# A change to a kernel

A Trainium2 kernel in raw Bass. Each change is traced through the code before it is run; then its result is given, and at the end why.

## The inputs

From the reference program:

~~~python
kernel_name = 'mk_rec_standalone_d1_rec_r8_13c186'
_drawn_inputs = setup_inputs
def setup_inputs(seed: int=0):
    np.random.seed(seed)
    _w = jnp.asarray
    def _rec_inputs():
        import jax
        import jax.numpy as jnp
        _rk = jax.random.key(seed)
        r_x = jax.random.randint(jax.random.fold_in(_rk, 1), (512, 26, 8), 0, 125000, jnp.int32)
        return r_x
    r_x = _rec_inputs()
    def _L0_rec_setup():
        import jax, jax.numpy as jnp
        import numpy as np
        V = 125000
        D = 64
        F = 26
        L = 8
        B = 512
        IN_DIM = F * D
        HIDDENS = (1024, 1024, 512)
        key = jax.random.key(seed)
        ks = jax.random.split(key, 4 + 4 * len(HIDDENS))
        inp = {}
        inp['x'] = jax.random.randint(ks[0], (B, F, L), 0, V, dtype=jnp.int64)
        inp['emb_table'] = jax.random.normal(ks[1], (V, D), dtype=jnp.float32) * 0.01
        ki = 2
        for i, h in enumerate(HIDDENS):
            inp[f'w1_{i}'] = jax.random.normal(ks[ki], (IN_DIM, h), dtype=jnp.float32) * 0.02
            inp[f'b1_{i}'] = jnp.zeros((h,), dtype=jnp.float32)
            inp[f'w2_{i}'] = jax.random.normal(ks[ki + 1], (h, IN_DIM), dtype=jnp.float32) * 0.02
            inp[f'b2_{i}'] = jnp.zeros((IN_DIM,), dtype=jnp.float32)
            ki += 2
        inp['lin_w'] = jax.random.normal(ks[ki], (IN_DIM, 1), dtype=jnp.float32) * 0.02
        inp['lin_b'] = jnp.zeros((1,), dtype=jnp.float32)
        return inp
    _L0_rec_all = _L0_rec_setup()
    _L0_rec_in = {k: v for k, v in _L0_rec_all.items() if k in ('emb_table', 'w1_0', 'b1_0', 'w2_0', 'b2_0', 'w1_1', 'b1_1', 'w2_1', 'b2_1', 'w1_2', 'b1_2', 'w2_2', 'b2_2', 'lin_w', 'lin_b')}
    del _L0_rec_all
    return {'r_x': r_x, 'L0_rec_emb_table': _L0_rec_in['emb_table'], 'L0_rec_w1_0': _L0_rec_in['w1_0'], 'L0_rec_b1_0': _L0_rec_in['b1_0'], 'L0_rec_w2_0': _L0_rec_in['w2_0'], 'L0_rec_b2_0': _L0_rec_in['b2_0'], 'L0_rec_w1_1': _L0_rec_in['w1_1'], 'L0_rec_b1_1': _L0_rec_in['b1_1'], 'L0_rec_w2_1': _L0_rec_in['w2_1'], 'L0_rec_b2_1': _L0_rec_in['b2_1'], 'L0_rec_w1_2': _L0_rec_in['w1_2'], 'L0_rec_b1_2': _L0_rec_in['b1_2'], 'L0_rec_w2_2': _L0_rec_in['w2_2'], 'L0_rec_b2_2': _L0_rec_in['b2_2'], 'L0_rec_lin_w': _L0_rec_in['lin_w'], 'L0_rec_lin_b': _L0_rec_in['lin_b']}
def setup_inputs(seed=0):
    import zlib
    import numpy as np
    out = dict(_drawn_inputs(seed))
    spreads = {'L0_rec_b1_0': (0.0, 0.8),
     'L0_rec_b2_0': (0.0, 0.429),
     'L0_rec_b1_1': (0.0, 0.8),
     'L0_rec_b2_1': (0.0, 0.8),
     'L0_rec_b1_2': (0.0, 2.0),
     'L0_rec_b2_2': (0.0, 2.0)}
    factors = {'L0_rec_emb_table': 8.0,
     'L0_rec_w1_0': 8.0,
     'L0_rec_w2_0': 8.0,
     'L0_rec_w1_1': 8.0,
     'L0_rec_w1_2': 6.874,
     'L0_rec_w2_2': 3.453}
    for name, (base, spread) in spreads.items():
        noise = np.random.default_rng([zlib.crc32(name.encode()), seed]).standard_normal(out[name].shape)
        drawn = base * np.exp(spread * noise) if base else spread * noise
        out[name] = jnp.asarray(drawn.astype(out[name].dtype))
    for name, factor in factors.items():
        out[name] = (out[name] * factor).astype(out[name].dtype)
    return out
~~~

## The kernel

This version passes the check below. Lines that stand in the diff are not repeated here, as marked.

~~~python
from contextlib import ExitStack
import concourse.bass as bass
from concourse import mybir
F32 = mybir.dt.float32
I32 = mybir.dt.int32
ALU = mybir.AluOpType
ACT = mybir.ActivationFunctionType
AX = mybir.AxisListType
P = 128
BATCH, FIELDS, LOOKUPS, DIM = 512, 26, 8, 64
IN_DIM = FIELDS * DIM
HIDDENS = (1024, 1024, 512)
LAYERS = len(HIDDENS)
FC = IN_DIM // P
FPC = P // DIM
HC = [h // P for h in HIDDENS]
QUADS = 4
# ... lines 18 to 34 stand in the diff
        self.first, self.width, self.base, self.chunks = first, width, base, chunks
class Tile:
# ... lines 37 to 47 stand in the diff
        quads = QUADS // self.side
        if quads > 1:
            return [Block(s * QUAD, QUAD, s * QCHUNKS, QCHUNKS) for s in range(quads)]
        return [Block(0, 2 * P, 0, 2), Block(2 * P, QUAD - 2 * P, 2, 1)]
    def rests(self):
        quads = QUADS // self.side
        return [(j, s * QUAD + QCHUNKS * P) for j in range(self.side) for s in range(quads)]
    def order(self, blocks, chunks):
        share = chunks // self.side
        return [(j * share + block.base + i, u) for u, block in enumerate(blocks)
                for j in range(self.side) for i in range(block.chunks)]
    def h_order(self, n):
        return self.order(self.h_blocks(n), HC[n])
# ... lines 61 to 91 stand in the diff
        self.columns = ALL[t].columns
        self.after = 0
def lay_out_chunks():
    chunks, held, at = [], [0] * RING, 0
    index = 0
    for tile in ALL:
        if tile.last:
            at = 0
        for k in range(FC):
            limit = LAST_RING if tile.last else RING
            if at + tile.columns > limit:
                at = 0
            chunk = Chunk(tile.t, k, at, index)
            chunk.after = max(held[at:at + tile.columns])
            for c in range(at, at + tile.columns):
                held[c] = len(chunks) + 1
# ... lines 108 to 151 stand in the diff
        def sem(name):
            return ctx.enter_context(nc.semaphore(name))
# ... lines 154 to 171 stand in the diff
            area = slot - SLOTS
            if area < RING // AREA:
                return rows[:, area * AREA * DIM:area * AREA * DIM + width]
            at = area - RING // AREA
            if at < 2:
                return w2[0][:, at, 0:width]
            at -= 2
            return w2[0][:, 2 + at // 3, at % 3 * 512:at % 3 * 512 + width]
# ... lines 180 to 193 stand in the diff
        bags_turned = sem("bags_turned")
        bags_copied = sem("bags_copied")
        bank_done = sem("bank_done")
        bank_copied = sem("bank_copied")
# ... lines 198 to 204 stand in the diff
        block = ctx.enter_context(nc.Block())
        @block.sync
        def _(sp):
            sp.dma_start(idx_all[:, 0:LOADED_FIRST], idx_d[:, 0:LOADED_FIRST]).then_inc(first_idx_in, 16)
# ... lines 209 to 230 stand in the diff
        @block.gpsimd
# ... lines 232 to 238 stand in the diff
                for g in range(chunk.columns):
                    nc.gpsimd.indirect_dma_start(
                        rows[:, (chunk.begin + g) * DIM:(chunk.begin + g + 1) * DIM], None, table_d,
                        bass.IndirectOffsetOnAxis(ap=idx_all[:, chunk.index + g:chunk.index + g + 1], axis=0),
                    ).then_inc(rows_in[at % LANDINGS], 16)
        @block.vector
        def _(dve):
            def add_rows(t, k):
                at = t * FC + k
                chunk = CHUNKS[at]
                dve.wait_ge(rows_in[at % LANDINGS], landed(at))
                if t and k == 0:
                    dve.wait_ge(bags_turned, bag_units_before(t))
                gathered = rows[:, chunk.begin * DIM:(chunk.begin + chunk.columns) * DIM]
                nc.vector.tensor_reduce(
# ... lines 254 to 333 stand in the diff
                nc.scalar.activation(y[:, 0:m], lin_ps[0:1, 0:m], ACT.Sigmoid,
                                     bias=lin_b[0:1, 0:1]).then_inc(y_ready, 1)
                if not tile.last:
                    act.wait_ge(y_ready, t + 1)
                    act.dma_start(out_d[:, FIRST_ROW[t]:FIRST_ROW[t] + m], y[:, 0:m]).then_inc(stored, 16)
# ... lines 339 to 464 stand in the diff
    import numpy as np
    import concourse.bacc as bacc
    from concourse.bass_utils import run_bass_kernel_spmd
    def given(name):
        return np.ascontiguousarray(inputs["L0_rec_" + name])
    x = np.asarray(inputs["r_x"])
    def by_partition(tile):
        part = x[FIRST_ROW[tile.t]:FIRST_ROW[tile.t] + tile.m]
        part = part.reshape(tile.m, FIELDS, tile.side, tile.lookups).transpose(2, 0, 1, 3)
        return part.reshape(P, FIELDS * tile.lookups)
    idx = np.ascontiguousarray(np.concatenate([by_partition(tile) for tile in ALL], axis=1))
    consts = np.zeros((P, CONSTS), np.float32)
    consts[:, IDENT:IDENT + P] = np.eye(P)
    consts[:, HALVES:HALVES + P // 2] = np.tile(np.eye(P // 2), (2, 1))
    consts[:, QUARTERS:QUARTERS + P // 4] = np.tile(np.eye(P // 4), (4, 1))
    def on_partitions(a):
        return a.reshape(-1, P).T
    params = np.ascontiguousarray(np.concatenate(
        [on_partitions(given(f"b1_{n}")) for n in range(3)] + [on_partitions(given(f"b2_{n}")) for n in range(3)]
        + [on_partitions(given("lin_w"))], axis=1))
    def quads(w):
        rows = w.shape[0]
# ... lines 487 to 493 stand in the diff
        arrays[f"w2_{n}"] = quads(given(f"w2_{n}"))
    nc = bacc.Bacc("TRN2", target_bir_lowering=False, num_devices=1)
# ... lines 496 to 502 stand in the diff
~~~

## The check

Each version is built for the chip and then run in the instruction-level simulator with its race detector on. The run must end, and the outputs must be finite and agree with the reference within bounds. A version can fail by a data race, a semaphore race, a deadlock, NaN or inf, wrong values, a read of memory that it has not written, or a refusal by the build. The simulator fills memory that was never written with NaN and refuses most reads of bytes that still belong to an earlier tile.

## Change 1, to the kernel above

~~~diff
--- before.py
+++ after.py
@@ -18,17 +18,18 @@
 QCHUNKS = FC // QUADS
 REST = P // QUADS
 QUAD = QCHUNKS * P + REST
-TILES = [128, 128, 128, 64, 32, 32]
+TILES = [32, 128, 128, 128, 64, 32]
 LAST = len(TILES) - 1
 FIRST_ROW = [sum(TILES[:t]) for t in range(len(TILES))]
-REDUCED_AFTER = [[1] * 6, [1] * 6, [2] * 6, [2] * 6, [1] * 6, [0] * 6]
-EARLY = [0] + [sum(r) for r in REDUCED_AFTER[:-1]]
-BAG_UNITS = [[4, 4, 4, 1]] * 5 + [[4, 4, 4, 1]]
-RING, LAST_RING = 80, 32
+ASIDE = {(128, 64): [1, 2, 2, 2, 2], (64, 32): [1, 2, 3, 2, 2]}
+REDUCED = {(32, 128): [0, 1, 1, 0], (128, 128): [0, 2, 2, 1], (128, 64): [1, 4, 4, 1], (64, 32): [1, 5, 4, 1]}
+REDUCED_IN = [REDUCED[pair] for pair in zip(TILES, TILES[1:])] + [[0] * 4]
+REDUCED_BEFORE = [0] + [sum(r) for r in REDUCED_IN[:-1]]
+BAG_UNITS = [4, 4, 4, 1]
+RING, LAST_RING = 64, 32
 AREA = 16
 LOADED_FIRST = 2 * FPC * LOOKUPS
-SLOTS = 6
-SLABS = LAYERS * FC
+SLOTS = 7
 HEAD = 2
 class Block:
     def __init__(self, first, width, base, chunks):
@@ -37,11 +38,16 @@
     def __init__(self, t):
         self.t, self.m = t, TILES[t]
         self.side = P // self.m
+        self.small = self.side > 1
         self.lookups = LOOKUPS // self.side
         self.columns = FPC * self.lookups
         self.last = t == LAST
+        self.aside = sum(ASIDE.get((TILES[t - 1], self.m), [])) if t else 0
+        self.bag_units = [1] * FC if self.small else BAG_UNITS
     def h_blocks(self, n):
         share = HIDDENS[n] // self.side
+        if self.small and n == 0:
+            return [Block(0, share, 0, share // P)]
         width = max(P, share // 2)
         return [Block(at, width, at // P, width // P) for at in range(0, share, width)]
     def f_blocks(self):
@@ -61,31 +67,51 @@
     def f_order(self):
         return self.order(self.f_blocks(), FC - 1) + [(FC - 1, len(self.f_blocks()))]
     def bag_order(self):
-        units = BAG_UNITS[self.t]
-        return list(enumerate(u for u, count in enumerate(units) for _ in range(count)))
-    def slabs(self):
-        return [(n, k) for n in range(LAYERS) for k, _ in (self.f_order() if n else self.bag_order())]
-    def h_bankwise(self, n):
-        return {1: 3, 2: 1, 4: 4}[self.side]
-    def f_bankwise(self, n):
-        return HC[n] // 2 if self.side == 4 else 4
+        return list(enumerate(u for u, count in enumerate(self.bag_units) for _ in range(count)))
+    def blocks_of(self, p):
+        return self.f_blocks() if p % 2 else self.h_blocks(p // 2)
+    def order_of(self, p):
+        if p % 2:
+            return self.h_order(p // 2)
+        return self.f_order() if p else self.bag_order()
+    def bankwise(self, p):
+        if p % 2:
+            return HC[p // 2] // 2 if self.side == 4 else 4
+        return {1: 3, 2: 1, 4: 4 if p else 1}[self.side]
+    def head(self, p):
+        return HEAD if p and len(self.blocks_of(p - 1)) > 1 else 0
+    def steps(self, p):
+        count, blocks = len(self.order_of(p)), len(self.blocks_of(p))
+        begin, head, whole = (0 if p else self.aside), self.head(p), count - self.bankwise(p)
+        return ([(at, 0) for at in range(begin, head)]
+                + [(at, s) for at in range(begin, whole) for s in range(1 if at < head else 0, blocks)]
+                + [(at, s) for s in range(blocks) for at in range(max(begin, whole), count) if s or at >= head])
+    def turns_at(self, p):
+        whole = len(self.order_of(p)) - self.bankwise(p)
+        return self.steps(p).index((whole + (self.bankwise(p) - 1) // 2, 1)) if len(self.blocks_of(p)) > 1 else None
+    def aside_at(self, p):
+        counts = [] if self.last or not ALL[self.t + 1].aside else ASIDE[self.m, TILES[self.t + 1]]
+        if not p or not counts or not counts[p - 1]:
+            return {}, {}
+        done, count = sum(counts[:p - 1]), counts[p - 1]
+        begin, end = self.head(p), len(self.steps(p)) - 2
+        if self.turns_at(p) is not None:
+            end = min(end, self.turns_at(p))
+        turned = {begin + (end - begin) * 2 * i // (2 * count): done + i for i in range(count)}
+        multiplied = {begin + (end - begin) * (2 * i + 1) // (2 * count) + 1: done + i for i in range(count)}
+        return turned, multiplied
 ALL = [Tile(t) for t in range(len(TILES))]
-def units_before(t, n=0, features=False):
-    at = 0
-    for tile in ALL[:t]:
-        at += sum(len(tile.h_blocks(i)) + len(tile.f_blocks()) + 1 for i in range(LAYERS))
-    tile = ALL[t]
-    at += sum(len(tile.h_blocks(i)) + len(tile.f_blocks()) + 1 for i in range(n))
-    return at + (len(tile.h_blocks(n)) if features else 0)
-def banks_before(t, n=0, features=False):
-    at = 0
-    for tile in ALL[:t]:
-        at += sum(len(tile.h_blocks(i)) + len(tile.f_blocks()) for i in range(LAYERS))
-    tile = ALL[t]
-    at += sum(len(tile.h_blocks(i)) + len(tile.f_blocks()) for i in range(n))
-    return at + (len(tile.h_blocks(n)) if features else 0)
+def units_before(t, p=0):
+    def of(tile, q):
+        return len(tile.blocks_of(q)) + q % 2
+    return sum(of(tile, q) for tile in ALL[:t] for q in range(2 * LAYERS)) + sum(of(ALL[t], q) for q in range(p))
+def features_before(t, n=0):
+    return sum(LAYERS * (len(tile.f_blocks()) + 1) for tile in ALL[:t]) + n * (len(ALL[t].f_blocks()) + 1)
+def banks_before(t, p=0):
+    return (sum(len(tile.blocks_of(q)) for tile in ALL[:t] for q in range(2 * LAYERS))
+            + sum(len(ALL[t].blocks_of(q)) for q in range(p)))
 def bag_units_before(t):
-    return sum(len(BAG_UNITS[i]) for i in range(t))
+    return sum(len(tile.bag_units) for tile in ALL[:t])
 class Chunk:
     def __init__(self, t, k, begin, index):
         self.t, self.k, self.begin, self.index = t, k, begin, index
@@ -108,44 +134,51 @@
             chunks.append(chunk)
             at += tile.columns
             index += tile.columns
-    return chunks
-CHUNKS = lay_out_chunks()
+    return chunks, held
+CHUNKS, HELD = lay_out_chunks()
 COLUMNS = sum(c.columns for c in CHUNKS)
 LANDINGS = 20
 def landed(at):
     return sum(16 * CHUNKS[i].columns for i in range(at % LANDINGS, at + 1, LANDINGS))
-def home(tile, i):
-    if not tile.last or i < FC:
-        return i % SLOTS
-    ring = [at % SLOTS for at in range(FC - SLOTS, FC)]
+def lay_out_slabs():
+    uses = []
+    for tile in ALL:
+        for p in range(2 * LAYERS):
+            order, last = tile.order_of(p), len(tile.blocks_of(p)) - 1
+            multiplied = tile.aside_at(p)[1]
+            for i, (at, s) in enumerate(tile.steps(p)):
+                if p % 2 == 0 and s == last:
+                    uses.append((tile.t, p // 2, order[at][0]))
+                if i in multiplied:
+                    uses.append((tile.t + 1, 0, multiplied[i]))
+    return uses
+USES = lay_out_slabs()
+USE = {use: i for i, use in enumerate(USES)}
+def lay_out_homes():
     areas = [SLOTS + a for a in range(RING // AREA)]
     w2 = SLOTS + len(areas)
-    inner = areas[LAST_RING // AREA:] + ring + areas[:LAST_RING // AREA] + [w2, w2 + 1]
-    if i < 2 * FC:
-        return inner[i - FC]
-    return w2 + 2 + i - 2 * FC
-def loads(t, i):
-    slot = home(ALL[t], i)
-    return (sum(home(ALL[b], at) == slot for b in range(t) for at in range(SLABS))
-            + sum(home(ALL[t], at) == slot for at in range(i + 1)))
-def used_before(t, i):
-    slot = home(ALL[t], i)
-    for b in range(t, -1, -1):
-        for at in reversed(range(i if b == t else SLABS)):
-            if home(ALL[b], at) == slot:
-                return b * SLABS + at + 1
-    return 0
+    inner = USE[LAST, 1, ALL[LAST].f_order()[0][0]]
+    ring = [(inner + i) % SLOTS for i in range(SLOTS)]
+    ends = areas[LAST_RING // AREA:] + ring + areas[:LAST_RING // AREA]
+    ends += [w2 + i for i in range(len(USES) - inner - len(ends))]
+    return [i % SLOTS for i in range(inner)] + ends
+HOMES = lay_out_homes()
+def loads(i):
+    return HOMES[:i + 1].count(HOMES[i])
+def used_before(i):
+    return max([at + 1 for at in range(i) if HOMES[at] == HOMES[i]], default=0)
 IDENT, HALVES, QUARTERS = 0, P, P + P // 2
 CONSTS = P + P // 2 + P // 4
 B1 = [0, HC[0], HC[0] + HC[1]]
 B2 = [sum(HC) + FC * n for n in range(3)]
 LIN_W = sum(HC) + 3 * FC
 PARAMS = LIN_W + FC
+BIAS_ROWS = 2 * LAYERS * QUADS
 def of_block(ap, tile, block):
     return ap.rearrange("p (j c) b -> p c j b", j=tile.side)[:, block.base:block.base + block.chunks]
 def by_side(ap, tile, block):
     return ap[:, 0:block.chunks * P].rearrange("p (i j b) -> p i j b", i=block.chunks, j=tile.side)
-def recommender(nc, idx_d, table_d, consts_d, params_d, lin_b_d, w1_d, w2_d, out_d):
+def recommender(nc, idx_d, table_d, consts_d, params_d, biases_d, lin_b_d, w1_d, w2_d, out_d):
     with ExitStack() as ctx:
         def sb(name, shape, dt=F32):
             return ctx.enter_context(nc.sbuf_tensor(name, shape, dt))
@@ -154,18 +187,23 @@
         idx_all = sb("idx_all", [P, COLUMNS], I32)
         rows = sb("rows", [P, RING * DIM])
         bags = sb("bags", [P, FC, P])
-        feat = sb("feat", [P, FC, P])
+        feats = [sb("feat0", [P, FC, P]), sb("feat1", [P, FC, P // 2])]
         hidden = sb("hidden", [P, max(HC), P])
         by_batch = sb("by_batch", [P, QUADS * QUAD])
-        summed = [sb(f"summed{i}", [P, 512]) for i in range(2)]
         consts = sb("consts", [P, CONSTS])
         params = sb("params", [P, PARAMS])
+        biases = sb("biases", [BIAS_ROWS, QUAD])
         lin_b = sb("lin_b", [1, 1])
         y = sb("y", [1, P])
         slots = [sb(f"slot{i}", [P, max(HIDDENS)]) for i in range(SLOTS)]
         w2 = [sb(f"w2_{n}_sb", [P, HC[n], IN_DIM]) for n in range(3)]
         ident = consts[:, IDENT:IDENT + P]
         sums = {2: consts[:, HALVES:HALVES + P // 2], 4: consts[:, QUARTERS:QUARTERS + P // 4]}
+        places = []
+        for tile in ALL:
+            places.append(1 - places[-1] if tile.aside else 0)
+        def feat_of(tile):
+            return feats[places[tile.t]][:, :, 0:tile.m]
         def slab_at(slot, width):
             if slot < SLOTS:
                 return slots[slot][:, 0:width]
@@ -180,14 +218,18 @@
         def bank(name):
             return ctx.enter_context(nc.psum_tensor(name, [P, 512], F32))
         acc = [bank(f"acc{i}") for i in range(QUADS)]
+        first_acc = bank("first_acc")
         turned = [bank(f"turned{i}") for i in range(2)]
         lin_ps = bank("lin_ps")
+        def sum_of(tile, p, s):
+            return first_acc if tile.small and p == 0 else acc[s]
+        def bag_bank(tile, u):
+            return lin_ps if u < tile.aside else turned[u % 2]
         first_idx_in = sem("first_idx_in")
         idx_in = sem("idx_in")
         small_in = sem("small_in")
         w2_in = [sem(f"w2_{n}_in") for n in range(3)]
-        homes = sorted({home(tile, i) for tile in ALL for i in range(SLABS)})
-        slab_in = {slot: sem(f"slab_in{slot}") for slot in homes}
+        slab_in = {slot: sem(f"slab_in{slot}") for slot in sorted(set(HOMES))}
         slabs_used = sem("slabs_used")
         rows_in = [sem(f"rows_in{i}") for i in range(LANDINGS)]
         rows_added = sem("rows_added")
@@ -198,7 +240,6 @@
         unit_turned = sem("unit_turned")
         unit_added = sem("unit_added")
         unit_ready = sem("unit_ready")
-        residual_ready = sem("residual_ready")
         lin_done = sem("lin_done")
         y_ready = sem("y_ready")
         stored = sem("stored")
@@ -209,22 +250,18 @@
             sp.dma_start(idx_all[:, LOADED_FIRST:], idx_d[:, LOADED_FIRST:]).then_inc(idx_in, 16)
             sp.dma_start(consts[:, :], consts_d).then_inc(small_in, 16)
             sp.dma_start(params[:, :], params_d).then_inc(small_in, 16)
+            sp.dma_start(biases[:, :], biases_d).then_inc(small_in, 16)
             sp.dma_start(lin_b[:, :], lin_b_d).then_inc(small_in, 16)
-            def load(tile, i):
-                n, k = tile.slabs()[i]
-                slot = home(tile, i)
-                before = used_before(tile.t, i)
+            for i, (t, n, k) in enumerate(USES):
+                slot, before = HOMES[i], used_before(i)
                 if before:
                     sp.wait_ge(slabs_used, before)
                 if SLOTS <= slot < SLOTS + RING // AREA:
-                    early = slot - SLOTS >= LAST_RING // AREA
-                    sp.wait_ge(rows_added, LAST * FC if early else len(TILES) * FC)
+                    area = (slot - SLOTS) * AREA
+                    sp.wait_ge(rows_added, max(HELD[area:area + AREA]))
                 elif slot >= SLOTS + RING // AREA and not before:
-                    sp.wait_ge(bank_done, banks_before(LAST, 1))
+                    sp.wait_ge(bank_done, banks_before(LAST, 2))
                 sp.dma_start(slab_at(slot, HIDDENS[n]), w1_d[n][k * P:(k + 1) * P, :]).then_inc(slab_in[slot], 16)
-            for tile in ALL:
-                for i in range(SLABS):
-                    load(tile, i)
             sp.wait_ge(y_ready, len(TILES))
             sp.dma_start(out_d[:, FIRST_ROW[LAST]:BATCH], y[:, 0:TILES[LAST]]).then_inc(stored, 16)
             sp.wait_ge(stored, 16 * len(TILES))
@@ -232,7 +269,7 @@
         def _(pool):
             pool.wait_ge(first_idx_in, 16)
             for at, chunk in enumerate(CHUNKS):
-                if chunk.index == LOADED_FIRST:
+                if chunk.index <= LOADED_FIRST < chunk.index + chunk.columns:
                     pool.wait_ge(idx_in, 16)
                 if chunk.after:
                     pool.wait_ge(rows_added, chunk.after)
@@ -254,80 +291,85 @@
                     bags[:, k, :].rearrange("p (f d) -> p f d", f=FPC),
                     gathered.rearrange("p (f l d) -> p f d l", f=FPC, d=DIM),
                     AX.X, ALU.add).then_inc(rows_added, 1)
-            def add(unit, u, out, turned_ap, other):
-                dve.wait_ge(unit_turned, unit + 1)
-                if u >= 2:
-                    dve.wait_ge(unit_ready, unit - 1)
-                nc.vector.tensor_tensor(out, turned_ap, other, ALU.add).then_inc(unit_added, 1)
-            dve.wait_ge(small_in, 48)
+            def add_features(u, features, turned_ap):
+                dve.wait_ge(unit_turned, u + 1)
+                nc.vector.tensor_tensor(features, turned_ap, features, ALU.add).then_inc(unit_added, 1)
             for tile in ALL:
-                t, m = tile.t, tile.m
-                for k in range(EARLY[t], FC):
+                t, m, feat = tile.t, tile.m, feat_of(tile)
+                for k in range(REDUCED_BEFORE[t], FC):
                     add_rows(t, k)
                 done = 0
-                for n in range(LAYERS):
-                    blocks = tile.h_blocks(n)
-                    bias = params[:, B1[n]:B1[n] + HC[n]].unsqueeze(2).to_broadcast([P, HC[n], m])
-                    first = units_before(t, n)
-                    for s, b in enumerate(blocks):
-                        add(first + s, first + s, by_side(summed[(first + s) % 2], tile, b),
-                            by_side(turned[(first + s) % 2], tile, b), of_block(bias, tile, b))
-                    dve.wait_ge(bank_done, banks_before(t, n, True))
-                    nc.vector.tensor_tensor(feat[:, :, 0:m], feat[:, :, 0:m],
-                                            params[:, B2[n]:B2[n] + FC].unsqueeze(2).to_broadcast([P, FC, m]),
-                                            ALU.add).then_inc(residual_ready, 1)
-                    for _ in range(REDUCED_AFTER[t][2 * n]):
+                for n in range(LAYERS + 1):
+                    for _ in range(REDUCED_IN[t][n]):
                         add_rows(t + 1, done)
                         done += 1
-                    dve.wait_ge(residual_ready, t * LAYERS + n + 1)
-                    blocks = tile.f_blocks()
-                    first = units_before(t, n, True)
-                    for s, b in enumerate(blocks):
-                        add(first + s, first + s, by_side(summed[(first + s) % 2], tile, b),
-                            by_side(turned[(first + s) % 2], tile, b), of_block(feat[:, 0:FC - 1, 0:m], tile, b))
-                    u = first + len(blocks)
-                    add(u, u, summed[u % 2][:, 0:m], turned[u % 2][:, 0:m], feat[:, FC - 1, 0:m])
-                    for _ in range(REDUCED_AFTER[t][2 * n + 1]):
-                        add_rows(t + 1, done)
-                        done += 1
+                    if n < LAYERS:
+                        u = units_before(t, 2 * n + 1)
+                        for b in tile.f_blocks():
+                            add_features(u, of_block(feat[:, 0:FC - 1], tile, b), by_side(turned[u % 2], tile, b))
+                            u += 1
+                        add_features(u, feat[:, FC - 1], turned[u % 2][:, 0:m])
         @block.scalar
         def _(act):
             for n in range(LAYERS):
                 act.dma_start(w2[n][:, :, :], w2_d[n].rearrange("(k p) n -> p k n", p=P)).then_inc(w2_in[n], 16)
             def copy_bags(tile, u):
-                begin, count = sum(BAG_UNITS[tile.t][:u]), BAG_UNITS[tile.t][u]
-                unit = bag_units_before(tile.t) + u
-                act.wait_ge(bags_turned, unit + 1)
-                nc.scalar.activation(feat[:, begin:begin + count, 0:tile.m],
-                                     turned[unit % 2][:, 0:count * tile.m].rearrange("p (k b) -> p k b", k=count),
+                begin, count = sum(tile.bag_units[:u]), tile.bag_units[u]
+                act.wait_ge(bags_turned, bag_units_before(tile.t) + u + 1)
+                nc.scalar.activation(feat_of(tile)[:, begin:begin + count],
+                                     bag_bank(tile, u)[:, 0:count * tile.m].rearrange("p (k b) -> p k b", k=count),
                                      ACT.Copy).then_inc(bags_copied, 1)
-            def copy_bank(bank_index, s, b):
-                act.wait_ge(bank_done, bank_index + 1)
-                nc.scalar.activation(by_batch[:, b.first:b.first + b.width], acc[s][:, 0:b.width],
+            def copy_bank(tile, p, s):
+                b = tile.blocks_of(p)[s]
+                act.wait_ge(bank_done, banks_before(tile.t, p) + s + 1)
+                nc.scalar.activation(by_batch[:, b.first:b.first + b.width], sum_of(tile, p, s)[:, 0:b.width],
                                      ACT.Copy).then_inc(bank_copied, 1)
-            def rectify(unit, out, source):
-                act.wait_ge(unit_added, unit + 1)
-                nc.scalar.activation(out, source, ACT.Relu).then_inc(unit_ready, 1)
-            def product(tile, blocks, first_bank, first_unit, target, copy_first):
-                for s in range(len(blocks) + 1):
-                    if copy_first and s < len(blocks):
-                        copy_bank(first_bank + s, s, blocks[s])
-                    if s:
-                        u = first_unit + s - 1
-                        rectify(u, of_block(target, tile, blocks[s - 1]), by_side(summed[u % 2], tile, blocks[s - 1]))
-                    if not copy_first and s < len(blocks):
-                        copy_bank(first_bank + s, s, blocks[s])
+            def rectify_hidden(tile, n, s):
+                b, u = tile.h_blocks(n)[s], units_before(tile.t, 2 * n) + s
+                act.wait_ge(unit_turned, u + 1)
+                if tile.small:
+                    last = nc.scalar.activation(of_block(hidden[:, 0:HC[n], 0:tile.m], tile, b),
+                                                by_side(turned[u % 2], tile, b), ACT.Relu)
+                else:
+                    for i in range(b.chunks):
+                        at = B1[n] + b.base + i
+                        last = nc.scalar.activation(hidden[:, b.base + i, :], turned[u % 2][:, i * P:(i + 1) * P],
+                                                    ACT.Relu, bias=params[:, at:at + 1])
+                last.then_inc(unit_ready, 1)
+            def rectify_features(tile, n, s):
+                feat, blocks = feat_of(tile), tile.f_blocks()
+                act.wait_ge(unit_added, features_before(tile.t, n) + s + 1)
+                if tile.small and s < len(blocks):
+                    features = of_block(feat[:, 0:FC - 1], tile, blocks[s])
+                    last = nc.scalar.activation(features, features, ACT.Relu)
+                elif tile.small:
+                    last = nc.scalar.activation(feat[:, FC - 1], feat[:, FC - 1], ACT.Relu)
+                else:
+                    for k in range(blocks[s].base, blocks[s].base + blocks[s].chunks) if s < len(blocks) else [FC - 1]:
+                        last = nc.scalar.activation(feat[:, k], feat[:, k], ACT.Relu,
+                                                    bias=params[:, B2[n] + k:B2[n] + k + 1])
+                last.then_inc(unit_ready, 1)
+            act.wait_ge(small_in, 64)
             for tile in ALL:
                 t, m = tile.t, tile.m
-                for u in range(len(BAG_UNITS[t])):
+                for u in range(tile.aside, len(tile.bag_units)):
                     copy_bags(tile, u)
-                for n in range(LAYERS):
-                    product(tile, tile.h_blocks(n), banks_before(t, n), units_before(t, n), hidden[:, 0:HC[n], 0:m],
-                            False)
-                    product(tile, tile.f_blocks(), banks_before(t, n, True), units_before(t, n, True),
-                            feat[:, 0:FC - 1, 0:m], tile.last and n == LAYERS - 1)
-                    u = units_before(t, n, True) + len(tile.f_blocks())
-                    rectify(u, feat[:, FC - 1, 0:m], summed[u % 2][:, 0:m])
+                for p in range(2 * LAYERS):
+                    n, blocks = p // 2, tile.blocks_of(p)
+                    for k in sorted(tile.aside_at(p)[0].values()):
+                        copy_bags(ALL[t + 1], k)
+                    copy_first = tile.last and p == 2 * LAYERS - 1
+                    for s in range(len(blocks) + 1):
+                        if copy_first and s < len(blocks):
+                            copy_bank(tile, p, s)
+                        if s and p % 2:
+                            rectify_features(tile, n, s - 1)
+                        elif s:
+                            rectify_hidden(tile, n, s - 1)
+                        if not copy_first and s < len(blocks):
+                            copy_bank(tile, p, s)
+                    if p % 2:
+                        rectify_features(tile, n, len(blocks))
                 if t:
                     act.wait_ge(stored, 16 * t)
                 act.wait_ge(lin_done, t + 1)
@@ -339,126 +381,154 @@
         @block.tensor
         def _(pe):
             def turn_bags(tile, u):
-                begin, count = sum(BAG_UNITS[tile.t][:u]), BAG_UNITS[tile.t][u]
-                unit, m = bag_units_before(tile.t) + u, tile.m
+                begin, count, m = sum(tile.bag_units[:u]), tile.bag_units[u], tile.m
+                unit = bag_units_before(tile.t) + u
                 pe.wait_ge(rows_added, tile.t * FC + begin + count)
                 if u >= 2:
                     pe.wait_ge(bags_copied, unit - 1)
                 for i in range(count):
-                    out, bag = turned[unit % 2][:, i * m:(i + 1) * m], bags[:, begin + i, :]
-                    if tile.side == 1:
+                    out, bag = bag_bank(tile, u)[:, i * m:(i + 1) * m], bags[:, begin + i, :]
+                    if tile.small:
+                        last = nc.tensor.matmul(out, bag, sums[tile.side], start=True, stop=True)
+                    else:
                         last = nc.tensor.transpose(out, bag, ident)
-                    else:
-                        last = nc.tensor.matmul(out, bag, sums[tile.side], start=True, stop=True)
                 last.then_inc(bags_turned, 1)
-            def turn(tile, u, bank_index, b):
-                pe.wait_ge(bank_copied, bank_index + 1)
+            def turn(tile, p, s):
+                b, u = tile.blocks_of(p)[s], units_before(tile.t, p) + s
+                pe.wait_ge(bank_copied, banks_before(tile.t, p) + s + 1)
                 if u >= 2:
-                    pe.wait_ge(unit_added, u - 1)
+                    pe.wait_ge(unit_ready, u - 1)
                 for i in range(b.chunks):
                     at = b.first + i * P
                     last = nc.tensor.transpose(turned[u % 2][:, i * P:(i + 1) * P], by_batch[:, at:at + P], ident)
                 last.then_inc(unit_turned, 1)
-            def turn_rest(tile, n):
-                m = tile.m
-                u = units_before(tile.t, n, True) + len(tile.f_blocks())
-                pe.wait_ge(unit_added, u - 1)
+            def turn_rest(tile, p):
+                m, u = tile.m, units_before(tile.t, p) + len(tile.blocks_of(p))
+                pe.wait_ge(unit_ready, u - 1)
                 for q, (j, rest) in enumerate(tile.rests()):
                     last = nc.tensor.matmul(turned[u % 2][q * REST:(q + 1) * REST, 0:m], by_batch[:, rest:rest + REST],
                                             ident[:, j * m:(j + 1) * m], start=True, stop=True)
                 last.then_inc(unit_turned, 1)
-            def product(tile, n, order, source, before_unit, blocks, share, first_bank, first_unit, slab, bankwise,
-                        head, last_turn):
-                t, m = tile.t, tile.m
-                def weights_at(at):
-                    if slab is None:
-                        return w2[n][:, order[at][0], :]
-                    return slab_at(home(tile, slab + at), HIDDENS[n])
+            def add_bias(tile, p, s):
+                n, b, m = p // 2, tile.blocks_of(p)[s], tile.m
+                quad = QUAD if p % 2 else HIDDENS[n] // QUADS
+                for j in range(tile.side):
+                    at = j * QUADS // tile.side * quad + b.first
+                    for column in range(0, b.width, quad):
+                        row = (0 if p % 2 else LAYERS * QUADS) + n * QUADS + (at + column) // quad
+                        width, first = min(b.width, quad), (at + column) % quad
+                        last = nc.tensor.matmul(sum_of(tile, p, s)[j * m:(j + 1) * m, column:column + width],
+                                                ident[0:BIAS_ROWS, row:row + 1].to_broadcast([BIAS_ROWS, m]),
+                                                biases[:, first:first + width], start=column == 0, stop=False)
+                return last
+            def first_step(tile, k, stop):
+                use, share = USE[tile.t, 0, k], HIDDENS[0] // tile.side
+                slab = slab_at(HOMES[use], HIDDENS[0])
+                pe.wait_ge(bags_copied, bag_units_before(tile.t) + k + 1)
+                pe.wait_ge(slab_in[HOMES[use]], 16 * loads(use))
+                for j in range(tile.side):
+                    last = nc.tensor.matmul(first_acc[j * tile.m:(j + 1) * tile.m, 0:share], feat_of(tile)[:, k],
+                                            slab[:, j * share:(j + 1) * share], start=False, stop=stop)
+                return last
+            def product(tile, p):
+                t, m, n, side = tile.t, tile.m, p // 2, tile.side
+                order, blocks, steps = tile.order_of(p), tile.blocks_of(p), tile.steps(p)
+                head, turns_at = tile.head(p), tile.turns_at(p)
+                turned_at, multiplied_at = tile.aside_at(p)
+                source = hidden[:, :, 0:m] if p % 2 else feat_of(tile)
+                share = (IN_DIM if p % 2 else HIDDENS[n]) // side
+                before, ends = len(blocks) - 1, len(order) - 1
                 def arrive(at):
-                    before_unit(order[at][1], at == 0 or order[at][1] != order[at - 1][1])
-                    if slab is not None:
-                        pe.wait_ge(slab_in[home(tile, slab + at)], 16 * loads(t, slab + at))
+                    k, unit = order[at]
+                    if at == 0 or unit != order[at - 1][1]:
+                        if p == 0:
+                            if tile.last or unit == 0:
+                                turn_bags(tile, unit)
+                            if not tile.last and unit + 1 < len(tile.bag_units):
+                                turn_bags(tile, unit + 1)
+                            pe.wait_ge(bags_copied, bag_units_before(t) + unit + 1)
+                        else:
+                            if p % 2 == 0 and unit == 1:
+                                turn_rest(tile, p - 1)
+                            pe.wait_ge(unit_ready, units_before(t, p - 1) + unit + 1)
+                    if p % 2 == 0:
+                        use = USE[t, n, k]
+                        pe.wait_ge(slab_in[HOMES[use]], 16 * loads(use))
                 def step(at, s):
-                    for j in range(tile.side):
+                    k = order[at][0]
+                    weights = w2[n][:, k, :] if p % 2 else slab_at(HOMES[USE[t, n, k]], HIDDENS[n])
+                    for j in range(side):
                         column = j * share + blocks[s].first
-                        last = nc.tensor.matmul(acc[s][j * m:(j + 1) * m, 0:blocks[s].width],
-                                                source[:, order[at][0], 0:m],
-                                                weights_at(at)[:, column:column + blocks[s].width],
-                                                start=at == 0, stop=at == len(order) - 1)
-                        if slab is None and at == s == j == 0:
+                        last = nc.tensor.matmul(acc[s][j * m:(j + 1) * m, 0:blocks[s].width], source[:, k],
+                                                weights[:, column:column + blocks[s].width],
+                                                start=at == 0 and not tile.small, stop=at == ends)
+                        if p % 2 and at == s == j == 0 and not tile.small:
                             last.then_inc(slabs_used, 1)
                     return last
-                whole = len(order) - bankwise
-                for at in range(head):
-                    arrive(at)
-                    last = step(at, 0)
-                    if slab is not None and len(blocks) == 1:
+                if tile.small and head:
+                    begun = add_bias(tile, p, 0)
+                    if p % 2:
+                        begun.then_inc(slabs_used, 1)
+                for i, (at, s) in enumerate(steps):
+                    if i == head:
+                        if p:
+                            turn(tile, p - 1, len(tile.blocks_of(p - 1)) - 1)
+                        if tile.small:
+                            for later in range(1 if head else 0, len(blocks)):
+                                begun = add_bias(tile, p, later)
+                                if p % 2 and later == 0:
+                                    begun.then_inc(slabs_used, 1)
+                    if s == 0:
+                        arrive(at)
+                    last = step(at, s)
+                    if at == ends:
+                        last.then_inc(bank_done, 1)
+                    elif p % 2 == 0 and s == before:
                         last.then_inc(slabs_used, 1)
-                if last_turn:
-                    last_turn()
-                for at in range(whole):
-                    if at >= head:
-                        arrive(at)
-                    for s in range(0 if at >= head else 1, len(blocks)):
-                        last = step(at, s)
-                    if slab is not None and (at >= head or len(blocks) > 1):
-                        last.then_inc(slabs_used, 1)
-                for s in range(len(blocks)):
-                    for at in range(whole, len(order)):
-                        if s == 0 and at >= head:
-                            arrive(at)
-                        if s or at >= head:
-                            last = step(at, s)
-                        if at == len(order) - 1:
-                            last.then_inc(bank_done, 1)
-                        elif slab is not None and s == len(blocks) - 1:
-                            last.then_inc(slabs_used, 1)
-                        if s and at - whole == (bankwise - 1) // 2:
-                            turn(tile, first_unit + s - 1, first_bank + s - 1, blocks[s - 1])
-                s = len(blocks) - 1
-                return lambda: turn(tile, first_unit + s, first_bank + s, blocks[s])
-            pe.wait_ge(small_in, 48)
+                    if i in turned_at:
+                        turn_aside(ALL[t + 1], turned_at[i])
+                    if i in multiplied_at:
+                        first_step(ALL[t + 1], multiplied_at[i], False).then_inc(slabs_used, 1)
+                    if i == turns_at:
+                        turn(tile, p, 0)
+                        assert len(blocks) <= 4
+                    elif turns_at is not None and s > 1 and at - (len(order) - tile.bankwise(p)) == (
+                            tile.bankwise(p) - 1) // 2:
+                        turn(tile, p, s - 1)
+            def turn_aside(tile, k):
+                if k == 0:
+                    pe.wait_ge(y_ready, tile.t - 1)
+                    add_bias(tile, 0, 0)
+                turn_bags(tile, k)
+            def first_product(tile):
+                if not tile.aside:
+                    add_bias(tile, 0, 0)
+                for k in range(tile.aside, FC):
+                    if k in (tile.aside, FC - 1):
+                        turn_bags(tile, k)
+                    if k + 1 < FC - 1:
+                        turn_bags(tile, k + 1)
+                    last = first_step(tile, k, k == FC - 1)
+                    last.then_inc(*((slabs_used, 1) if k < FC - 1 else (bank_done, 1)))
+            pe.wait_ge(small_in, 64)
             for n in range(LAYERS):
                 pe.wait_ge(w2_in[n], 16)
             for tile in ALL:
                 t, m = tile.t, tile.m
-                def bags_first(u, new):
-                    if new:
-                        if tile.last or u == 0:
-                            turn_bags(tile, u)
-                        if not tile.last and u + 1 < len(BAG_UNITS[t]):
-                            turn_bags(tile, u + 1)
-                        pe.wait_ge(bags_copied, bag_units_before(t) + u + 1)
-                def hidden_first(n):
-                    def before_unit(u, new):
-                        if new:
-                            pe.wait_ge(unit_ready, units_before(t, n) + u + 1)
-                    return before_unit
-                def features_first(n):
-                    def before_unit(u, new):
-                        if new and u == 1:
-                            turn_rest(tile, n)
-                        if new:
-                            pe.wait_ge(unit_ready, units_before(t, n, True) + u + 1)
-                    return before_unit
-                last_turn = None
-                for n in range(LAYERS):
-                    blocks = tile.h_blocks(n)
-                    last_turn = product(tile, n, tile.f_order() if n else tile.bag_order(), feat,
-                                        features_first(n - 1) if n else bags_first, blocks, HIDDENS[n] // tile.side,
-                                        banks_before(t, n), units_before(t, n), n * FC, tile.h_bankwise(n),
-                                        HEAD if n else 0, last_turn)
-                    last_turn = product(tile, n, tile.h_order(n), hidden, hidden_first(n), tile.f_blocks(),
-                                        IN_DIM // tile.side, banks_before(t, n, True), units_before(t, n, True), None,
-                                        tile.f_bankwise(n), HEAD if len(blocks) > 1 else 0, last_turn)
-                before_unit, seen = features_first(LAYERS - 1), None
-                last_turn()
+                for p in range(2 * LAYERS):
+                    if tile.small and p == 0:
+                        first_product(tile)
+                    else:
+                        product(tile, p)
+                blocks = tile.f_blocks()
+                turn(tile, 2 * LAYERS - 1, len(blocks) - 1)
                 if t:
                     pe.wait_ge(y_ready, t)
                 for at, (k, unit) in enumerate(tile.f_order()):
-                    before_unit(unit, unit != seen)
-                    seen = unit
-                    last = nc.tensor.matmul(lin_ps[0:1, 0:m], params[:, LIN_W + k:LIN_W + k + 1], feat[:, k, 0:m],
+                    if unit == 1 and tile.f_order()[at - 1][1] == 0:
+                        turn_rest(tile, 2 * LAYERS - 1)
+                    pe.wait_ge(unit_ready, units_before(t, 2 * LAYERS - 1) + unit + 1)
+                    last = nc.tensor.matmul(lin_ps[0:1, 0:m], params[:, LIN_W + k:LIN_W + k + 1], feat_of(tile)[:, k],
                                             start=at == 0, stop=at == FC - 1)
                 last.then_inc(lin_done, 1)
 def kernel(**inputs):
@@ -487,7 +557,12 @@
         whole = w[:, :QUADS * QCHUNKS * P].reshape(rows, QUADS, QCHUNKS * P)
         rest = w[:, QUADS * QCHUNKS * P:].reshape(rows, QUADS, REST)
         return np.ascontiguousarray(np.concatenate([whole, rest], axis=2).reshape(rows, IN_DIM))
-    arrays = {"idx": idx, "table": given("emb_table"), "consts_in": consts, "params_in": params,
+    biases = np.zeros((BIAS_ROWS, QUAD), np.float32)
+    for n in range(3):
+        biases[n * QUADS:(n + 1) * QUADS] = quads(given(f"b2_{n}").reshape(1, IN_DIM)).reshape(QUADS, QUAD)
+        row = (LAYERS + n) * QUADS
+        biases[row:row + QUADS, 0:HIDDENS[n] // QUADS] = given(f"b1_{n}").reshape(QUADS, HIDDENS[n] // QUADS)
+    arrays = {"idx": idx, "table": given("emb_table"), "consts_in": consts, "params_in": params, "biases_in": biases,
               "lin_b_in": given("lin_b").reshape(1, 1)}
     for n in range(3):
         arrays[f"w1_{n}"] = given(f"w1_{n}")
@@ -496,7 +571,7 @@
     d = {name: nc.dram_tensor(name, a.shape, mybir.dt.from_np(a.dtype), kind="ExternalInput").ap()
          for name, a in arrays.items()}
     out = nc.dram_tensor("out", (1, BATCH), F32, kind="ExternalOutput").ap()
-    recommender(nc, d["idx"], d["table"], d["consts_in"], d["params_in"], d["lin_b_in"],
+    recommender(nc, d["idx"], d["table"], d["consts_in"], d["params_in"], d["biases_in"], d["lin_b_in"],
                 [d[f"w1_{n}"] for n in range(3)], [d[f"w2_{n}"] for n in range(3)], out)
     r = run_bass_kernel_spmd(nc, [arrays], core_ids=[0])
     return r.results[0]["out"].reshape(BATCH, 1)
~~~

### Trace

Step 1. The diff, hunk by hunk.
- Constants: `TILES` is reordered to [32,128,128,128,64,32]; `ASIDE`, `REDUCED` and `REDUCED_IN` are new; `RING` goes 80 to 64 and `SLOTS` 6 to 7.
- `Tile`: phases p = 0..5 with `steps`, `head`, `turns_at`, `aside_at`.
- Counters `units_before`, `features_before`, `banks_before`; slab layout `USES`, `HOMES`.
- Buffers: `feats` (two), `biases`; `summed` is removed; PSUM gains `first_acc`.
- SP: one biases load and slab loads in `USES` order. Pool: a changed index wait.
- DVE: reductions by `REDUCED_IN`, feature adds in place, hidden adds removed.
- ACT: bias inside Relu for full tiles, bag copies for the next tile.
- PE: bias matmuls for small tiles, `turn_aside`, `first_step`, one `product`.
- Host: the `biases` array.

Step 2. Space. Per partition: idx 3328, rows 16384, bags 6656, feats 6656+3328, hidden 4096, by_batch 6656, consts 896, params 288, biases 1664, lin_b 4, y 512, slots 28672, w2 133120. The sum is 212260 bytes, against about 208 KiB (224 KiB less the 16 KiB descriptor scratch, as the Trainium skill's SBUF page counts it). Alignment of `lin_b` adds at most a few dozen bytes. PSUM: 4+1+2+1 = 8 banks. Both fit.

Step 3. Small loads and indices. `small_in` receives four increments of 16, and PE and ACT wait for 64. DVE no longer reads params or consts, so its dropped wait costs nothing. `LOADED_FIRST` is 32 and tile 0 uses 4 columns per chunk, so the chunk with index 32 meets `chunk.index <= LOADED_FIRST < chunk.index + chunk.columns`, and Pool waits there. At most 64/4 = 16 chunks fit the ring, under 20 landings, so no two chunks in flight share a `rows_in`.

Step 4. Do the bias matmuls address legal bytes? For p odd with side 4, quad is 416, blocks are 256 and 160 wide, and `at = j*416 + b.first`, giving row n*4+j and column 0 or 256. For p = 0 with side 2, columns 0 and 256 take rows 12+2j and 13+2j. Each j owns its own quadrants, and `start=column == 0` clears the bits there once; later matmuls use start=False. By the PSUM page this is the right accumulation form.

Step 5. Slab counting. `USES` appends a slab when `s == last`, then any aside slab at that step; PE increments in the same order. The last slab of an even phase gets `bank_done`, and its `slabs_used` comes from the next odd phase's first matmul or first bias. Asides end before `len(steps) - 2`, so the order holds. For the last tile, inner slabs are 26: 11 in areas and ring, 15 in w2[0]; the last one reaches row 2+12//3 = 6, under 8. This place holds.

Step 6. In-place features. DVE writes `feat` after `unit_turned`, which PE issues after its matmuls reading feat; matmuls complete in program order. ACT rectifies after `unit_added`, and PE reads after `unit_ready`. `turned[u % 2]` is rewritten after `unit_ready >= u-1`, which covers unit u-2. No unordered pair appears.

Step 7. Asides: can PE's wait on `rows_added` be met where it stands? Take t = 3 (128 rows) followed by tile 4 (64). `ASIDE[128, 64]` is [1,2,2,2,2], and `REDUCED[128, 64]` is [1,4,4,1].

DVE for tile 3, after its own 13 chunks, has `rows_added` = 4*13 = 52. At n = 0 it runs one `add_rows(4, 0)`, reaching 53. Then it runs four block adds and `add_features(u, feat[:, FC - 1], ...)`, each behind `dve.wait_ge(unit_turned, u + 1)`. Only after the rest's add does n = 1 begin, with four more reductions.

PE at p = 1 has one aside, k = 0, needing 53: met.

PE at p = 2: `head` is 2 because phase 1 has four blocks. Two h blocks, 13 chunks, bankwise 3, whole 10, so the steps begin (0,0),(1,0),(0,1),(1,1),(2,0),(2,1),(3,0). `turns_at` is the index of (11,1): 20+3+1 = 24, and `end` = min(24, 24) = 24. In `aside_at(2)`, done = 1 and count = 2, so turned = {2: 1, 13: 2}.

Step 8. Walk PE through p = 2. Steps 0 and 1 wait for unit 0 and run. At i = 2, `turn(tile, p - 1, 3)` turns the last feature block, then step (0,1) runs. Then `i in turned_at` calls `turn_aside(ALL[4], 1)`, whose `turn_bags` says `pe.wait_ge(rows_added, tile.t * FC + begin + count)` = 52+1+1 = 54.

The value is 53. The 54th increment is DVE's `add_rows(4, 1)`, in iteration n = 1, behind the rest's add of n = 0. That add waits for the `unit_turned` of the rest unit. Who issues it? `turn_rest(tile, p - 1)` inside `arrive`, under `p % 2 == 0 and unit == 1`. `f_order` of a full tile gives three chunks per unit, so unit 1 starts at at = 3, which is step i = 6. PE stands at i = 2 and never gets there.

Step 9. Could anything else release it? `rows_added` is incremented only in DVE's `add_rows`. `unit_turned` is incremented only by PE's `turn` and `turn_rest`, and the only other call of `turn_rest` is in the final linear loop, for phase 5. DVE takes its queue in order, and no reduction for chunk 1 of tile 4 stands earlier, since `REDUCED_BEFORE` and n = 0 give exactly one. ACT meanwhile waits in `rectify_features` for the same rest's `unit_added`. The cycle is PE on DVE on PE, independent of timing. The same shape recurs at p = 4 with k = 5 (n = 2 reductions behind the rest of layer 1), and for 64 to 32 at p = 2.

Step 10. Does a fault come sooner, in tiles 0 to 2? Those have no asides (`ASIDE` has no key for their pairs). For 128 to 128, PE takes all bags after p = 5, when DVE is free. Bank reuse: `acc[0]` is rewritten after `turn(p, 0)` waited its copy, and the others after the last turn at `head`; `by_batch` is recopied only after a `bank_done` later than the rest's read. `first_acc` starts with the bias in each small tile. `lin_ps` for asides waits `y_ready >= 3`. The broadcast of `ident[0:BIAS_ROWS, row:row + 1]` as stationary operand is a zero step in the free dimension; the Trainium skill does not say it is refused.

Step 11. Weighing. Space is tight but fits, and no race stands out. The wait for 54 at tile 3, phase 2, step 2 is unmeetable on every schedule. The forecast is a hang of PE, DVE and ACT there.

Verdict before the run: it deadlocks (chance of passing: 4 in 100).

### Result

The version deadlocked.

~~~text
DeadlockException: Deadlock detected!
simulate(): machine quiescent with 61 timeline(s) still parked — deadlock:
  core 0 I-2820: parked on SemWait { wait: SyncWait { sync_type: semaphore, id: 153, ant_name: Some("rows_added"), wait_mode: sem_ge_imm, wait_value: Some(54), wait_reg: None }, receive_overhead_ns: 8 }
  core 0 I-3286: parked on SemWait { wait: SyncWait { sync_type: semaphore, id: 158, ant_name: Some("unit_turned"), wait_mode: sem_ge_imm, wait_value: Some(62), wait_reg: None }, receive_overhead_ns: 7 }
  core 0 I-330: parked on SemWait { wait: SyncWait { sync_type: semaphore, id: 132, ant_name: Some("slabs_used"), wait_mode: sem_ge_imm, wait_value: Some(133), wait_reg: None }, receive_overhead_ns: 0 }
[cut]
~~~

## Trying a fix

Step 8 found it: PE waits for `rows_added` 54, tile 4's second chunk, before `turn_rest`. Even-phase asides must begin once unit 1 arrives. At phase 5, step 3, the next `turn_bags` also precedes the previous bag's awaited copy out of `lin_ps`; it needs that wait.

~~~diff
--- before.py
+++ after.py
@@ -96,4 +96,6 @@
         done, count = sum(counts[:p - 1]), counts[p - 1]
         begin, end = self.head(p), len(self.steps(p)) - 2
+        if p % 2 == 0:
+            begin = self.steps(p).index(([unit for _, unit in self.order_of(p)].index(1), 0))
         if self.turns_at(p) is not None:
             end = min(end, self.turns_at(p))
@@ -385,5 +387,7 @@
                 unit = bag_units_before(tile.t) + u
                 pe.wait_ge(rows_added, tile.t * FC + begin + count)
-                if u >= 2:
+                if 0 < u < tile.aside:
+                    pe.wait_ge(bags_copied, unit)
+                elif u >= 2:
                     pe.wait_ge(bags_copied, unit - 1)
                 for i in range(count):
~~~

Phase 2 asides now start at step 6 for tile 3 and 12 for tile 4, after `turn_rest`, so DVE reaches 5 and 6 reductions and ACT its bag copies. Multiplications stay before step 24, and `USES` follows the same schedule. The added copy wait is reachable, since ACT copies each phase's bags first. No storage is added. The later tiles have not yet run, so a hidden fault remains the main risk. Chance of passing: 86 in 100.

The patched version passed the check.

The run confirms that all tiles complete with agreeing values and no reported race; the patched version was not run on a chip. The patch cures the fault and gives up aside work between `head` and unit 1 in phases 2 and 4. More reductions in `REDUCED` alone would not suffice: for 64 to 32, phase 2 would wait at step 8 for a copy behind step 12's `turn_rest`. The `bags_copied` hunk was not tested alone.

## Why change 1 failed

An in-order engine must not wait for an increment whose producer first needs something that the same engine issues only later. PE, DVE and ACT each run in program order here, so no schedule breaks such a cycle. Before the change PE turned a tile's bags only at that tile's start, with nothing of the previous tile left to issue.

A second rule comes from the shared bank. All aside bags use `lin_ps`, so each turn must follow the copy of the bag just before it. The wait for the copy two bags back suits the two alternating `turned` banks only.

A chip would likely hang too (not run): the code's waits cannot be met on any schedule, and the Trainium skill's debugging page lists unsatisfiable semaphore waits as a cause of hangs.

The trace in hindsight. The forecast was right, and steps 7 to 9 decided it. Step 11's "no race stands out" passes over one that the failing run never reached. In phase 5 of tile 3, `begin` 2, `end` 5 and count 2 give `turned` {2: 7, 3: 8} and `multiplied` {3: 7, 5: 8}. At i = 3 the failing version would turn bag 8 into `lin_ps` having waited only for the copy of bag 6, while ACT may still be reading bag 7 from the same columns. The patched version waits for the copy of bag 7 there. The recurrences in step 9 follow from the same arithmetic but were not reached; the new `begin` applies to every even phase with asides and removes them. Step 10's doubt about the broadcast stationary operand is settled for the build and simulator, since tile 0's biases use it and the passing run checked the values. That says nothing about the chip.

To carry over. When work for the next tile is interleaved into an in-order engine's stream, count for each inserted wait which increment meets it, and check that the producer does not first need something the same stream issues only after that wait. Where the inserted work uses one buffer instead of two, check that its reuse wait names the last use, not the one before.
